# A change to a kernel

A Trainium2 kernel in raw Bass for eight cores. Each change is traced through the code before it is run; then its result is given, and at the end why.

## The inputs

From the reference program:

~~~python
kernel_name = 'mk_conv_preact_d2_conv_nchw256_b1e158'
_drawn_inputs = setup_inputs
def setup_inputs(seed: int = 0):
    np.random.seed(seed)
    _w = jnp.asarray
    def _rec_inputs():
        import jax
        import jax.numpy as jnp
        _gk = jax.random.key(seed)
        x = -0.000125 + 0.9999 * jax.random.normal(jax.random.fold_in(_gk, 1), (8, 256, 128, 128), jnp.float32)
        return x
    x = _rec_inputs()
    def _L0_conv_setup():
        import jax, jax.numpy as jnp
        import numpy as np
        HEADS = 4
        DIM_HEAD = 32
        EPS = 1e-05
        key = jax.random.key(seed)
        ks = jax.random.split(key, 4)
        B, dim, H, W = (8, 256, 128, 128)
        hidden = HEADS * DIM_HEAD
        x = jax.random.normal(ks[0], (B, dim, H, W), dtype=jnp.float32)
        qkv_w = jax.random.normal(ks[1], (3 * hidden, dim), dtype=jnp.float32) * (1.0 / np.sqrt(dim))
        conv_w = jax.random.normal(ks[2], (dim, hidden), dtype=jnp.float32) * (1.0 / np.sqrt(hidden))
        conv_b = jax.random.normal(ks[3], (dim,), dtype=jnp.float32) * 0.01
        gamma = jnp.ones((dim,), dtype=jnp.float32)
        beta = jnp.zeros((dim,), dtype=jnp.float32)
        return {'x': x, 'qkv_w': qkv_w, 'conv_w': conv_w, 'conv_b': conv_b, 'gamma': gamma, 'beta': beta}
    _L0_conv_all = _L0_conv_setup()
    _L0_conv_in = {k: v for k, v in _L0_conv_all.items() if k in ('qkv_w', 'conv_w', 'conv_b', 'gamma', 'beta', )}
    del _L0_conv_all
    def _L1_conv_setup():
        import jax, jax.numpy as jnp
        import numpy as np
        key = jax.random.key(seed)
        k1, k2, k3, k4 = jax.random.split(key, 4)
        B, C, O, H, W = (32, 256, 256, 56, 56)
        HID = max(C // 16, 8)
        x = jax.random.normal(k1, (B, C, H, W), dtype=jnp.float32)
        w_conv = jax.random.normal(k2, (O, C, 1, 1), dtype=jnp.float32) / np.sqrt(C)
        w_se1 = jax.random.normal(k3, (HID, C), dtype=jnp.float32) / np.sqrt(C)
        w_se_out = jax.random.normal(k4, (O * C, HID), dtype=jnp.float32) / np.sqrt(HID)
        return {'x': x, 'w_conv': w_conv, 'w_se1': w_se1, 'w_se_out': w_se_out}
    _L1_conv_all = _L1_conv_setup()
    _L1_conv_in = {k: v for k, v in _L1_conv_all.items() if k in ('w_conv', 'w_se1', 'w_se_out', )}
    del _L1_conv_all
    return {
        "x": x,
        "L0_conv_qkv_w": _L0_conv_in["qkv_w"],
        "L0_conv_conv_w": _L0_conv_in["conv_w"],
        "L0_conv_conv_b": _L0_conv_in["conv_b"],
        "L0_conv_gamma": _L0_conv_in["gamma"],
        "L0_conv_beta": _L0_conv_in["beta"],
        "L1_conv_w_conv": _L1_conv_in["w_conv"],
        "L1_conv_w_se1": _L1_conv_in["w_se1"],
        "L1_conv_w_se_out": _L1_conv_in["w_se_out"],
    }
def setup_inputs(seed=0):
    import zlib
    import numpy as np
    out = dict(_drawn_inputs(seed))
    spreads = {'L0_conv_gamma': (1.0, 0.6), 'L0_conv_beta': (0.0, 0.1)}
    factors = {'L0_conv_qkv_w': 8.0, 'L0_conv_conv_w': 8.0, 'L0_conv_conv_b': 8.0}
    for name, (base, spread) in spreads.items():
        noise = np.random.default_rng([zlib.crc32(name.encode()), seed]).standard_normal(out[name].shape)
        drawn = base * np.exp(spread * noise) if base else spread * noise
        out[name] = jnp.asarray(drawn.astype(out[name].dtype))
    for name, factor in factors.items():
        out[name] = (out[name] * factor).astype(out[name].dtype)
    return out
~~~

## The kernel

This version passes the check below. Parts that the changes do not touch are left out, as marked.

~~~python
import concourse.bass as bass
from concourse import mybir
from contextlib import ExitStack
F32 = mybir.dt.float32
F32R = mybir.dt.float32r
BF16 = mybir.dt.bfloat16
ALU = mybir.AluOpType
ACT = mybir.ActivationFunctionType
AXX = mybir.AxisListType.X
P = 128
HEADS, DH = 4, 32
HID = HEADS * DH
GC = 8
T = 512
NT = T // P
EPS = 1e-5
BIG = 3.0e38
PARTS = ((0, 0), (0, 1), (1, 0))
def block_program(nc, x, x_tok, qkv_t, conv_t, vecs_in, w1_t, se1_t, se_w, out):
    NCH = x.shape[0]
    NH = x.shape[2]
    N = NCH * T
    C = NH * P
    J = se1_t.shape[2]
    S1C = C + 2
    JS = P // J
    PAIRS = NCH // 2
    pieces = [(c, 2) for c in range(0, NCH - 8, 2)] + [(c, 1) for c in range(NCH - 8, NCH - 1)]
    q_dram = nc.dram_tensor("q_dram", (NCH, P, T), F32, kind="Internal").ap()
    se_dram = nc.dram_tensor("se_dram", (P, J // 2, C), F32, kind="Internal").ap()
    ctx = ExitStack()
    with ctx:
        def sb(name, shape, dtype=F32):
            return ctx.enter_context(nc.sbuf_tensor(name, shape, dtype))
        def sem(name):
            return ctx.enter_context(nc.semaphore(name))
# ... lines 37 to 46 left out
        WB = wT[:, :, 0:C]
# ... lines 48 to 61 left out
        WS = e_hl[:, :, :, :].rearrange("p t s c -> p (t s c)").rearrange("p (s h o) -> p s h o", s=2, h=NH)
        xhl = sb("xhl", [P, 2, 2, NH, T], F32R)
        qhl = sb("qhl", [P, 2, 2 * T], F32R)
        qhl_tok = qhl[:, :, :].rearrange("p u (t s c) -> p u t s c", t=NT, s=2)
        xt = sb("xt", [P, 2, NT * C])
        xt_v = xt[:, :, :].rearrange("p u (t c) -> p u t c", t=NT)
        xt_hl = sb("xt_hl", [P, NT, S1C + C], F32R)
# ... lines 69 to 77 left out
        MT = sb("MT", [P, C])
# ... lines 79 to 84 left out
        MOST = NCH - 10
        SIDE = [MOST + 2 * n for n in range(3)]
        side_mean, side_sq, side_dev, side_dd, side_d = (ctxm[:, n * len(SIDE):(n + 1) * len(SIDE)] for n in range(5))
        side_shift = ctxm[:, 32:34]
        MORE = MOST / (NCH - MOST)
# ... lines 90 to 92 left out
        DEVS, D2S, VS = (sm[:, n:n + 2, :] for n in (0, 4, 6))
        pz = bn[:, :, :, :].rearrange("p h c s -> p (h c s)")[:, 0:C]
        spread = pz[:, :].rearrange("p (h c) -> p h c", h=NH)
        bn_rest = bn[:, :, :, :].rearrange("p h c s -> p (h c s)")[:, C:]
        qs = bn_rest[:, 0:NCH]
        qinv = bn_rest[:, NCH:NCH + 2 * NT * HEADS].rearrange("p (u a) -> p u a", u=2)
        DV, NADSQ, ADSQ, DEVSQ, MEANX = NM, SVAR, D2, DEV, VAR1
        hid = convT[:, 0:4]
        sq_cols = [convT[:, 4 + NH * n:4 + NH * (n + 1)] for n in range(PAIRS)]
        se1R = gram[:, :].rearrange("p (h m) -> p h m", h=NH)
        weights = sT[:, 1, :]
        xt_flat = xt_hl[:, :, :].rearrange("p t c -> p (t c)")
        pair_slots = [xhl[:, 0, :, :, :],
                      xt_flat[:, 0:4 * T].rearrange("p (c s n) -> p c s n", c=2, s=2),
                      qhl[:, :, :].rearrange("p c (s n) -> p c s n", s=2)]
        q_pairs = [pair_slots[n % 3] for n in range(PAIRS)]
        raw_slots = [work[:, 2 * w * T:2 * (w + 1) * T].rearrange("p (c n) -> p c n", c=2) for w in (3, 0, 1)]
        raw_slots = [xt[:, 0, :].rearrange("p (c n) -> p c n", c=2), raw_slots[0],
                     xt[:, 1, :].rearrange("p (c n) -> p c n", c=2)] + raw_slots[1:]
        raw_slot = [n % 5 for n in range(PAIRS)]
        raw_use = [raw_slot[:n + 1].count(raw_slot[n]) for n in range(PAIRS)]
        q_raw = [raw_slots[raw_slot[n]] for n in range(PAIRS)]
        scratch = work[:, 4 * T:6 * T].bitcast(BF16).rearrange("p (c n) -> p c n", c=4)
        scratch_last = [wide[:, h * T:(h + 1) * T].bitcast(BF16).rearrange("p (c n) -> p c n", c=2) for h in range(NH)]
        se_0 = work[:, :].rearrange("p (j o) -> p j o", j=J)
        se_1 = [xhl[:, 1, :, :, :].rearrange("p s h n -> p (s h n)").bitcast(F32).rearrange("p (j o) -> p j o", j=J // 2),
                xt[:, :, :].rearrange("p u c -> p (u c)").rearrange("p (j o) -> p j o", j=J // 2)]
        def se_sb(h, j):
            return se_0[:, j, :] if h == 0 else se_1[j // (J // 2)][:, j % (J // 2), :]
        x1_first = xt_flat[:, 0:4 * T].rearrange("p (s h n) -> p s h n", s=2, h=NH)
        PS = ctx.enter_context(nc.psum_tensor("PS", [P, 8, T], F32))
        ps_k = [PS[:, 0, :], PS[:, 7, :]]
        ps_qc, ps_qt, ps_eT, ps_qT = PS[:, 1, :], PS[:, 2, :], PS[:, 3, :], PS[:, 4, :]
        ps_S, ps_gram = PS[:, 5, 0:S1C], PS[:, 6, 0:2 * HID]
        mix_ring = [PS[:, 2 * n:2 * n + 2, :] for n in range(4)]
        ring = [PS[:, n, :] for n in (4, 5, 6, 7)]
        ps_sT, ps_ctx = [PS[:, 3, 0:P], PS[:, 2, 0:P]], PS[:, 3, C:C + P]
        ps_mt, ps_gm = PS[:, 5, 0:C], PS[:, 3, 0:C]
        ps_wb = [PS[:, 2, 0:C], PS[:, 3, 0:C]]
        ps_gmean1, ps_dev1, ps_hid, ps_const = PS[:, 0, 0:NH], PS[:, 0, 8:8 + NH], PS[:, 0, 16:17], PS[:, 0, 24:24 + NH]
        ps_gvar1 = PS[:, 1, 0:NH]
        ps_gmean, ps_gvar = (PS[:, 4, n:n + NH] for n in (0, 8))
        ps_ymean, ps_yvar = PS[:, 4, 64:64 + NH], PS[:, 6, 2 * HID:2 * HID + NH]
        ps_ctxm = PS[:, 7, 0:P]
        ps_qbias, ps_vbias = PS[:, 4, 0:1], PS[:, 0, P:2 * P]
        x_in = [sem(f"x_in{n}") for n in range(len(pieces))]
        x_last = [sem(f"x_last{h}") for h in range(NH)]
        wqk_in, wc_in, w1_in, se1_in, vec_in = (sem(n) for n in ("wqk_in", "wc_in", "w1_in", "se1_in", "vec_in"))
        se_bounced, se_in = sem("se_bounced"), [sem(f"se_in{h}") for h in range(NH)]
        pool_step, consts = sem("pool_step"), sem("consts")
# ... lines 143 to 159 left out
        gram_ready, mu_ready, gm_ps, ymean_ps, pz_ready, yvar_ps, yvar_ready, a_ready = (
            sem(n) for n in ("gram_ready", "mu_ready", "gm_ps", "ymean_ps", "pz_ready", "yvar_ps", "yvar_ready", "a_ready"))
        q_in = [sem(f"q_in{n}") for n in range(5)]
        mixh_act, mixh_pool, mixl_ready = (sem(n) for n in ("mixh_act", "mixh_pool", "mixl_ready"))
        ring_full, ring_used, sq_done = sem("ring_full"), sem("ring_used"), sem("sq_done")
        mean1_ready, gmean1_ps, var1_ready, gvar1_ps, gvar1_ready, dev1_ready, vec1_ready = (
            sem(n) for n in ("mean1_ready", "gmean1_ps", "var1_ready", "gvar1_ps", "gvar1_ready", "dev1_ready", "vec1_ready"))
        se1r_ready, hidden_ps, hidden_exp, weights_ready = (sem(n) for n in ("se1r_ready", "hidden_ps", "hidden_exp", "weights_ready"))
        wb_ps, wb_ready, wsh_ready, ws_ready, const_ps = (
            sem(n) for n in ("wb_ps", "wb_ready", "wsh_ready", "ws_ready", "const_ps"))
        x1f_ready, x1h_ready, x1l_pool, x1l_dve, x1_used = (sem(n) for n in ("x1f_ready", "x1h_ready", "x1l_pool", "x1l_dve", "x1_used"))
        stored = sem("stored")
        SE_PIECES = 4
        SE_IN = [16 * 4, 16 * 3]
        MIXED = NH * PAIRS
        LOWS = PAIRS + 1
        WIDE = 5
        SQUARES = PAIRS - WIDE
        block = ctx.enter_context(nc.Block())
        def mix_high_ready(engine, n):
            engine.wait_ge(q_in[raw_slot[n]], 16 * raw_use[n])
            if n >= 3:
                engine.wait_ge(ring_full, NH * (n - 2))
            elif n == 0:
                engine.wait_ge(qc_ps, NCH - 1)
            elif n == 1:
                engine.wait_ge(S_ps, NCH)
            else:
                engine.wait_ge(gram_ps, NCH)
        @block.sync
        def _(sp):
            for n, (c, size) in enumerate(pieces):
                sp.dma_start(x_sb[:, c:c + size, :, :].rearrange("p c h n -> p c (h n)"),
                             x[c:c + size].rearrange("c p h n -> p c (h n)")).then_inc(x_in[n], 16)
                if n == 1:
                    sp.dma_start(wT[:, :, :], qkv_t).then_inc(wqk_in, 16)
            for h in range(NH):
                sp.dma_start(x_sb[:, NCH - 1, h, :], x[NCH - 1, :, h, :]).then_inc(x_last[h], 16)
            def load_tokens(g):
                u = g % 2
                if g >= 2:
                    sp.wait_ge(xtl_ready, g - 1)
                sp.dma_start(xt_v[:, u, :, :], x_tok[g]).then_inc(xt_in[u], 16)
            def spill(g):
                sp.wait_ge(qT_sb, g + 1)
                sp.dma_start(q_dram[g], qT[:, g % 2, :]).then_inc(q_st[g % 2], 16)
            def load_queries(n):
                if n >= 5:
                    sp.wait_ge(mixl_ready, n - 4 + LOWS - PAIRS)
                sp.dma_start(q_raw[n], q_dram[2 * n:2 * n + 2].rearrange("c p n -> p c n"))\
                  .then_inc(q_in[raw_slot[n]], 16)
            def load_se(h, k):
                js = slice(k * (J // SE_PIECES), (k + 1) * (J // SE_PIECES))
                dst = se_0 if h == 0 else xt[:, :, :].rearrange("p u c -> p (u c)").rearrange("p (j o) -> p j o", j=J // 2)
                off = 0 if h == 0 else J // 2
                sp.dma_start(dst[:, js.start - off:js.stop - off, :], se_w[h][:, js, :]).then_inc(se_in[h], 16)
            for h in range(NH):
                sp.wait_ge(x_last[h], 16)
            for g in range(2):
                load_tokens(g)
            sp.dma_start(convT[:, :], conv_t).then_inc(wc_in, 16)
            sp.dma_start(vecs[:, :, :], vecs_in).then_inc(vec_in, 16)
            sp.dma_start(w1T[:, :, :], w1_t).then_inc(w1_in, 16)
            sp.dma_start(se1T[:, :, :], se1_t).then_inc(se1_in, 16)
# ... lines 224 to 238 left out
            sp.wait_ge(eT_ps, NCH)
            load_queries(3)
            sp.wait_ge(ql_ready, NCH)
            sp.wait_ge(qT_ps, NCH)
            load_queries(4)
            spill(NCH - 1)
            for u in range(2):
                sp.wait_ge(q_st[u], 16 * (NCH // 2))
            sp.wait_ge(se_bounced, 16)
            sp.wait_ge(qc_ps, NCH)
            for n in range(5, PAIRS):
                load_queries(n)
                if n == 8:
                    sp.dma_start(se_1[0], se_dram).then_inc(se_in[1], 16)
            for low_of, h, k in ((11, 0, 3), (12, 1, 3), (13, 0, 0), (14, 0, 1), (15, 1, 2)):
                sp.wait_ge(mixl_ready, low_of + 1 + LOWS - PAIRS)
                load_se(h, k)
            sp.wait_ge(sq_done, NH * WIDE)
            load_se(0, 2)
            for n in range(NCH):
                if n < NCH - 1:
                    sp.wait_ge(ring_used, MIXED + NH * (n + 1))
                    sp.dma_start(out[n], x_sb[:, n, :, :]).then_inc(stored, 16)
                else:
                    for h in range(NH):
                        sp.wait_ge(ring_used, MIXED + NH * n + h + 1)
                        sp.dma_start(out[n, :, h, :], x_sb[:, n, h, :]).then_inc(stored, 16)
            sp.wait_ge(stored, 16 * (NCH - 1 + NH))
        @block.gpsimd
        def _(pool):
            gp = nc.gpsimd
            steps = [0]
            def step(ins):
                steps[0] += 1
                ins.then_inc(pool_step, 1)
                pool.wait_ge(pool_step, steps[0])
# ... lines 275 to 287 left out
            for g in range(2):
                pool.wait_ge(xh_ready, g + 1)
                gp.tensor_tensor(xhl[:, g, 1, :, :], x_sb[:, g, :, :], xhl[:, g, 0, :, :].bitcast(F32),
                                 ALU.subtract).then_inc(xl_ready, 1)
            halves = bn[:, 1, SIDE[0]:SIDE[0] + 2 * len(SIDE), :].rearrange("p (n c) (s k) -> p n (c s) k", c=2, k=3)
            step(gp.memset(halves[:, :, :, 0], T / 2.0))
            pool.wait_ge(shift_seen, 1)
            step(gp.tensor_scalar(side_shift[:, 0:1], bn[:, 1, 0, 1:2], 0.5, None, ALU.mult))
            pool.sem_inc(shift_ready, 1)
            pool.wait_ge(side_sums, len(SIDE))
            step(gp.tensor_tensor(side_dev, side_mean, bn[:, 1, 0, 1:2].to_broadcast([P, len(SIDE)]), ALU.subtract))
            step(gp.tensor_tensor(side_dd, side_dev, side_dev, ALU.mult))
            step(gp.tensor_scalar(side_d, side_dd, T / 2.0, None, ALU.mult))
            step(gp.tensor_tensor(halves[:, :, :, 2], side_sq[:, :, None].to_broadcast([P, len(SIDE), 4]),
                                  side_d[:, :, None].to_broadcast([P, len(SIDE), 4]), ALU.subtract))
            step(gp.tensor_copy(halves[:, :, :, 1], side_mean[:, :, None].to_broadcast([P, len(SIDE), 4])))
            pool.sem_inc(side_ready, 1)
            pool.wait_ge(xgvar_ready, 1)
            gp.tensor_tensor(RR, S1, powers[:, :], ALU.pow).then_inc(xdev_ready, 1)
            def low_tokens(g):
                pool.wait_ge(xth_ready, g + 1)
                gp.tensor_tensor(xt_hl[:, :, S1C:S1C + C], xt_v[:, g % 2, :, :], xt_hl[:, :, 0:C].bitcast(F32),
                                 ALU.subtract).then_inc(xtl_ready, 1)
            low_tokens(0)
            for g in range(NCH):
                u = g % 2
                pool.wait_ge(q_inv, g + 1)
                q4 = q_sb[:, u, :, :].rearrange("p (t e) d -> p t e d", e=HEADS)
                gp.tensor_tensor(q4, q4, qinv[:, u, :].rearrange("p (t e) -> p t e", e=HEADS)[:, :, :, None]
                                 .to_broadcast([P, NT, HEADS, DH]), ALU.mult).then_inc(qn_ready, 1)
                if g + 1 < NCH:
                    low_tokens(g + 1)
                pool.wait_ge(qh_ready, g + 1)
                gp.tensor_tensor(qhl_tok[:, u, :, 1, :], q_tok[:, u, :, :], qhl_tok[:, u, :, 0, :].bitcast(F32),
                                 ALU.subtract).then_inc(ql_ready, 1)
            def mix_high(n):
                mix_high_ready(pool, n)
                gp.tensor_copy(q_pairs[n][:, :, 0, :], q_raw[n]).then_inc(mixh_pool, 1)
            def mix_low(n):
                if n < 3:
                    pool.wait_ge(mixh_act, n + 1)
                elif n % 2 == 0:
                    pool.wait_ge(mixh_act, n // 2 + 2)
                else:
                    pool.wait_ge(mixh_pool, n // 2)
                for c in ((0, 1), (1, 2)) if n == 1 else ((0, 2),):
                    gp.tensor_tensor(q_pairs[n][:, c[0]:c[1], 1, :], q_raw[n][:, c[0]:c[1], :],
                                     q_pairs[n][:, c[0]:c[1], 0, :].bitcast(F32), ALU.subtract).then_inc(mixl_ready, 1)
                    if n == 1 and c[0] == 0:
                        pool.wait_ge(vec_in, 16)
                        pool.wait_ge(yvar_ready, 1)
                        step(gp.tensor_tensor(RS, VB, powers[:, :], ALU.pow))
                        gp.tensor_tensor(A, RS, vecs[:, 1, :], ALU.mult).then_inc(a_ready, 1)
            for n in range(3):
                mix_low(n)
            for n in range(3, PAIRS):
                if n % 2 == 1:
                    mix_high(n)
                mix_low(n)
            gp.tensor_tensor(AD, A, DELTA, ALU.mult)
            step(gp.tensor_tensor(TT, vecs[:, 0, :], DELTA, ALU.add))
            gp.tensor_tensor(MEANX, meanx[:, :], AD, ALU.add)
            gp.tensor_tensor(ADSQ, AD, AD, ALU.mult)
            step(gp.tensor_tensor(TT, vecs[:, 0, :], TT, ALU.subtract))
            gp.tensor_scalar(NADSQ, ADSQ, -1.0, None, ALU.mult)
            step(gp.tensor_tensor(CC, TT, A, ALU.mult))
            step(gp.tensor_tensor(CC, CC, vecs[:, 2, :], ALU.add))
            gp.tensor_tensor(MEAN1, CC, MEANX, ALU.add).then_inc(mean1_ready, 1)
            pool.wait_ge(se1_in, 16)
            gp.tensor_copy(se1R[:, :, :].rearrange("p h (j i) -> p (h j) i", i=JS),
                           se1T[:, :, :].rearrange("p h j -> p (h j)")[:, :, None].to_broadcast([P, NH * J, JS])).then_inc(se1r_ready, 1)
            pool.wait_ge(ring_full, NH * (PAIRS - 2))
            step(gp.tensor_copy(x1_first[:, 0, :, :], x_sb[:, 0, :, :]))
            gp.tensor_tensor(x1_first[:, 1, :, :], x_sb[:, 0, :, :], x1_first[:, 0, :, :].bitcast(F32),
                             ALU.subtract).then_inc(x1f_ready, 1)
            pool.wait_ge(gvar1_ready, 1)
# ... lines 364 to 366 left out
            def low(n, h):
                pool.wait_ge(x1h_ready, NH * (n - 1) + h + 1)
                b = (n + 1) % 2
                gp.tensor_tensor(xhl[:, b, 1, h, :], x_sb[:, n, h, :], xhl[:, b, 0, h, :].bitcast(F32),
                                 ALU.subtract).then_inc(x1l_pool, 1)
# ... lines 372 to 376 left out
        def _(act):
            sc = nc.scalar
            act.wait_ge(wqk_in, 16)
            act.wait_ge(consts, 1)
            sc.activation(sinv[:, :], ones[:, 0:1], ACT.Exp)
            sc.activation(xt_hl[:, :, C:S1C], ones[:, 0:NT * (S1C - C)].rearrange("p (t c) -> p t c", t=NT), ACT.Copy)
            def high(g):
                if g >= 2:
                    act.wait_ge(qc_ps, g - 1)
                sc.activation(xhl[:, g % 2, 0, :, :], x_sb[:, g, :, :], ACT.Copy).then_inc(xh_ready, 1)
            act.wait_ge(x_in[0], 16)
            for g in range(2):
                high(g)
            act.wait_ge(shift_ready, 1)
            for n, c in enumerate(SIDE):
                for k in range(2):
                    if c + k < NCH - 8:
                        act.wait_ge(x_in[(c + k) // 2], 16)
                    else:
                        act.wait_ge(x_in[(NCH - 8) // 2 + c + k - (NCH - 8)], 16)
                sc.activation(side_out[:, 2 * n, :, :], x_sb[:, c:c + 2, 1, :], ACT.Copy, scale=1.0 / (2 * T),
                              accum_out=side_mean[:, n:n + 1])
                sc.activation(side_out[:, 2 * n + 1, :, :], x_sb[:, c:c + 2, 1, :], ACT.Square, scale=-0.5,
                              bias=side_shift[:, 0:1], accum_out=side_sq[:, n:n + 1]).then_inc(side_sums, 1)
            act.wait_ge(xdev_ready, 1)
            for w in (1, 0):
                cols = slice(w * HID, (w + 1) * HID)
                for h in range(NH):
                    sc.activation(wqk[:, 0, h, cols], wT[:, h, cols], ACT.Copy, scale=RR[:, h:h + 1]).then_inc(wh_ready, 1)
            def exp_k(g):
                u = g % 2
                act.wait_ge(negmax_ready, g + 1)
                if g >= 2:
                    act.wait_ge(eT_ps, g - 1)
                sc.activation(e_k[:, u, :], ps_k[u], ACT.Exp, bias=shifts[:, (g + 1) % 3, 0:1]).then_inc(ek_ready, 1)
            def rescale(g):
                u = g % 2
                if g >= 2:
                    act.wait_ge(acc_done, g - 1)
                sc.activation(alpha[:, u:u + 1], shifts[:, g % 3, 0:1], ACT.Exp, scale=-1.0,
                              bias=shifts[:, (g + 1) % 3, 0:1]).then_inc(alpha_ready, 1)
            def copy_eT(g):
                act.wait_ge(eT_ps, g + 1)
                if g >= 1:
                    act.wait_ge(S_ps, g)
                sc.activation(e_hl[:, :, 0, :], ps_eT.rearrange("p (t c) -> p t c", t=NT), ACT.Copy).then_inc(eh_ready, 1)
            def high_tokens(g):
                act.wait_ge(xt_in[g % 2], 16 * (g // 2 + 1))
                if g >= 1:
                    act.wait_ge(S_ps, g)
                sc.activation(xt_hl[:, :, 0:C], xt_v[:, g % 2, :, :], ACT.Copy).then_inc(xth_ready, 1)
            def copy_qc(g):
                act.wait_ge(qc_ps, g + 1)
                if g >= 2:
                    act.wait_ge(qt_ps, g - 1)
                sc.activation(qc[:, g % 2, :], ps_qc, ACT.Identity, bias=qbias[:, 0:1]).then_inc(qc_sb, 1)
            def exp_q(g):
                act.wait_ge(q_shift, g + 1)
                sc.activation(q_sb[:, g % 2, :, :], q_sb[:, g % 2, :, :], ACT.Exp).then_inc(q_exp, 1)
            def high_q(g):
                act.wait_ge(qn_ready, g + 1)
                if g >= 2:
                    act.wait_ge(gram_ps, g - 1)
                sc.activation(qhl_tok[:, g % 2, :, 0, :], q_tok[:, g % 2, :, :], ACT.Copy).then_inc(qh_ready, 1)
            def copy_qT(g):
                act.wait_ge(qT_ps, g + 1)
                if g >= 2:
                    act.wait_ge(q_st[g % 2], 16 * (g // 2))
                sc.activation(qT[:, g % 2, :], ps_qT, ACT.Copy, accum_out=qs[:, g:g + 1]).then_inc(qT_sb, 1)
            high_tokens(0)
            act.wait_ge(qbias_ps, 1)
            sc.activation(qbias[:, :], ps_qbias, ACT.Copy).then_inc(qbias_ready, 1)
            for g in range(NCH + 1):
                if g >= 1:
# ... lines 451 to 456 left out
                    exp_k(g)
                    if g == 0:
                        act.wait_ge(qbias_ready, 1)
                    copy_qc(g)
                    rescale(g)
                if g == 1:
                    exp_q(0)
                if 1 <= g < NCH:
                    high_tokens(g)
                if g + 2 < NCH:
                    high(g + 2)
            act.wait_ge(vbias_ps, 1)
            sc.activation(vbias[:, :], ps_vbias, ACT.Copy).then_inc(vbias_ready, 1)
            def mix_high(n):
                mix_high_ready(act, n)
                sc.activation(q_pairs[n][:, :, 0, :], q_raw[n], ACT.Copy).then_inc(mixh_act, 1)
            mix_high(0)
            high_q(NCH - 1)
            act.wait_ge(sT_ps, 1)
            sc.activation(sT[:, 0, :], ps_sT[0], ACT.Copy, scale=RR[:, 0:1]).then_inc(sT_act, 1)
            copy_qT(NCH - 1)
            mix_high(1)
            act.wait_ge(mt_ps, 1)
            sc.activation(MT[:, :], ps_mt, ACT.Copy).then_inc(mt_ready, 1)
            sc.activation(MThl[:, 0, :], ps_mt, ACT.Copy).then_inc(mth_ready, 1)
            def squares(n, h):
                pairs = (2 * n, 2) if n < WIDE else (WIDE + n, 1)
                act.wait_ge(ring_used, NH * (sum(pairs) - 1) + h + 1)
                earlier = NH * n + h - (n > WIDE)
                if earlier >= 1:
                    act.wait_ge(sq_done, earlier)
                sc.activation(scratch if pairs[1] == 2 else scratch_last[h], x_sb[:, 2 * pairs[0]:2 * sum(pairs), h, :], ACT.Square,
                              scale=float(N) ** -0.5, bias=NB[:, h:h + 1], accum_out=sq_cols[n][:, h:h + 1]).then_inc(sq_done, 1)
            mix_high(2)
            mix_high(4)
            for u in range(2):
                act.wait_ge(q_st[u], 16 * (NCH // 2))
            for n in range(SQUARES):
                squares(n, 0)
                if 2 * n + 6 < PAIRS:
                    mix_high(2 * n + 6)
                squares(n, 1)
            def high_mixed(n):
                for h in range(NH):
                    if n == 1:
                        act.wait_ge(ring_full, MIXED)
                    elif n == 2:
                        act.wait_ge(wb_ps, NH)
                    elif h == 0:
                        act.wait_ge(x1_used, n - 2)
                    else:
                        act.wait_ge(ring_full, MIXED + NH * (n - 1))
                    sc.activation(xhl[:, (n + 1) % 2, 0, h, :], x_sb[:, n, h, :], ACT.Copy).then_inc(x1h_ready, 1)
            high_mixed(1)
            act.wait_ge(hidden_ps, 1)
            sc.activation(hid[:, 0:1], ps_hid, ACT.Exp, scale=-1.0).then_inc(hidden_exp, 1)
            for h in range(NH):
                act.wait_ge(wb_ps, h + 1)
                sc.activation(WS[:, 0, h, :], ps_wb[h], ACT.Copy, scale=R1[:, h:h + 1]).then_inc(wsh_ready, 1)
            for n in range(2, NCH):
                high_mixed(n)
        @block.tensor
        def _(pe):
            mm = nc.tensor.matmul
            transpose = nc.tensor.transpose
            pe.wait_ge(consts, 1)
            def warm(n, dst=ps_k[0]):
                for _ in range(n):
                    mm(dst[:, 0:P], ident[:, :], ident[:, :], start=True, stop=True)
            pe.wait_ge(xmost_ready, 1)
            mm(ps_gmean, group[:, :], CC, start=True, stop=False)
            pe.wait_ge(x_in[-1], 16)
            warm(10)
            pe.wait_ge(xstat_ready, 1)
            mm(ps_gmean, group[:, :], mv[:, 1, :, 0], start=False, stop=True).then_inc(xmean_ps, 1)
            warm(3)
            pe.wait_ge(xvar_ready, 1)
            for n in range(2):
                ins = mm(ps_gvar, group[:, :], VS[:, n, :], start=(n == 0), stop=(n == 1))
            ins.then_inc(xgvar_ps, 1)
            def project(dst, g, w):
                n = 0
                for h in range(NH):
                    if g == 0:
                        pe.wait_ge(wh_ready, NH * (1 - w) + h + 1)
                    for a, b in PARTS:
                        if g == 0 and a == 1:
                            pe.wait_ge(wl_ready, NH * (1 - w) + h + 1)
                        last = mm(dst, wqk[:, a, h, w * HID:(w + 1) * HID], xhl[:, g % 2, b, h, :],
                                  start=(n == 0), stop=(n == len(PARTS) * NH - 1))
                        n += 1
                return last
            def product_k(g):
                pe.wait_ge(xl_ready, g + 1)
                if g >= 2:
                    pe.wait_ge(ek_ready, g - 1)
                project(ps_k[g % 2], g, 1).then_inc(k_ps, 1)
            def product_q(g):
                if g >= 1:
                    pe.wait_ge(qc_sb, g)
                project(ps_qc, g, 0).then_inc(qc_ps, 1)
            def tokens_of(dst, src):
                for t in range(NT):
                    last = transpose(dst[:, t * P:(t + 1) * P], src[:, t * P:(t + 1) * P], ident[:, :])
                return last
            def transpose_k(g):
                pe.wait_ge(ek_ready, g + 1)
                if g >= 1:
                    pe.wait_ge(el_ready, g)
                tokens_of(ps_eT, e_k[:, g % 2, :]).then_inc(eT_ps, 1)
            def transpose_q(g):
                pe.wait_ge(qc_sb, g + 1)
                if g >= 1:
                    pe.wait_ge(q_shift, g)
                tokens_of(ps_qt, qc[:, g % 2, :]).then_inc(qt_ps, 1)
            def transpose_back(g):
                pe.wait_ge(qn_ready, g + 1)
                if g >= 1:
                    pe.wait_ge(qT_sb, g)
                for t in range(NT):
                    last = transpose(ps_qT[:, t * P:(t + 1) * P], q_tok[:, g % 2, t, :], ident[:, :])
                last.then_inc(qT_ps, 1)
            def product_S(g):
                pe.wait_ge(el_ready, g + 1)
                pe.wait_ge(xtl_ready, g + 1)
                if g >= 1:
                    pe.wait_ge(acc_done, g)
                for t in range(NT):
                    high, low = xt_hl[:, t, 0:S1C], xt_hl[:, t, S1C:S1C + C]
                    mm(ps_S, e_hl[:, t, 0, :], high, start=(t == 0), stop=False)
                    mm(ps_S[:, 0:C], e_hl[:, t, 0, :], low, start=False, stop=False)
                    last = mm(ps_S, e_hl[:, t, 1, :], high, start=False, stop=(t == NT - 1))
                last.then_inc(S_ps, 1)
            def gram_matrix(g):
                pe.wait_ge(ql_ready, g + 1)
                for t in range(NT):
                    last = mm(ps_gram, qhl_tok[:, g % 2, t, 0, :],
                              qhl_tok[:, g % 2, t, :, :].rearrange("p s c -> p (s c)"),
                              start=(g == 0 and t == 0), stop=(g == NCH - 1 and t == NT - 1))
                last.then_inc(gram_ps, 1)
            warm(6)
            for g in range(NCH):
# ... lines 599 to 601 left out
                if g == 0:
                    pe.wait_ge(mr_ready, 1)
                    for h in range(NH):
                        ins = mm(ps_qbias, wT[:, h, 0:HID], MR[:, h:h + 1], start=(h == 0), stop=(h == NH - 1))
                    ins.then_inc(qbias_ps, 1)
                if g >= 2:
# ... lines 608 to 622 left out
            for h in range(NH):
                ins = mm(ps_vbias, spread[:, h, :], wT[:, h, 2 * HID:3 * HID], start=(h == 0), stop=(h == NH - 1))
            ins.then_inc(vbias_ps, 1)
            product_S(NCH - 1)
# ... lines 627 to 630 left out
            ins.then_inc(sT_ps, 1)
            transpose_back(NCH - 1)
            pe.wait_ge(vbias_ready, 1)
            warm(1)
            pe.wait_ge(sT_act, 1)
            pe.wait_ge(sT_dve, 1)
            for h in range(NH):
                ins = mm(ps_ctx, sT[:, h, :], wT[:, h, 2 * HID:3 * HID], start=(h == 0), stop=(h == NH - 1))
            ins.then_inc(ctx_ps, 1)
            gram_matrix(NCH - 1)
            warm(1)
            pe.wait_ge(wc_in, 16)
            pe.wait_ge(ctxm_ready, 1)
            mm(ps_mt, ctxm[:, :], convT[:, :], start=True, stop=True).then_inc(mt_ps, 1)
            def mixed(n):
                pe.wait_ge(mixl_ready, n + 1 if n == 0 else n + 1 + LOWS - PAIRS)
                for h in range(NH):
                    if n >= 2:
                        pe.wait_ge(ring_used, NH * (n - 2) + h + 1)
                    for c in range(2):
                        for m, (a, b) in enumerate(PARTS):
                            last = mm(mix_ring[n % 2 * NH + h][:, c, :], MThl[:, a, h * P:(h + 1) * P],
                                      q_pairs[n][:, c, b, :], start=(m == 0), stop=(m == len(PARTS) - 1))
                    last.then_inc(ring_full, 1)
            pe.wait_ge(qc_sb, NCH)
            pe.wait_ge(q_shift, NCH)
            warm(2)
            pe.wait_ge(mt_ready, 1)
            pe.wait_ge(gram_ready, 1)
            mm(ps_gm, gram_q[:, :], MT[:, :], start=True, stop=True).then_inc(gm_ps, 1)
            pe.wait_ge(mu_ready, 1)
            for h in range(NH):
                ins = mm(ps_ymean[:, h:h + 1], MT[:, h * P:(h + 1) * P], mu[:, 1:2], start=True, stop=True)
            ins.then_inc(ymean_ps, 1)
            pe.wait_ge(pz_ready, 1)
            for h in range(NH):
                ins = mm(ps_yvar[:, h:h + 1], pz[:, h * P:(h + 1) * P], ones[:, 0:1], start=True, stop=True)
            ins.then_inc(yvar_ps, 1)
            for n in range(PAIRS):
                if n == 0:
                    pe.wait_ge(mtl_ready, 1)
# ... lines 672 to 675 left out
            pe.wait_ge(ring_used, MIXED - 3)
            mm(ps_gmean1, group[:, :], MEAN1, start=True, stop=True).then_inc(gmean1_ps, 1)
            mm(ps_gvar1, group[:, :], NADSQ, start=True, stop=False)
            pe.wait_ge(w1_in, 16)
            pe.wait_ge(ring_used, MIXED - 2)
            for h in range(NH):
                mm(ps_wb[h], ident[:, :], w1T[:, h, :], start=True, stop=False)
            for n in range(SQUARES):
                if n == SQUARES - 1:
                    pe.wait_ge(vec1_ready, 1)
                    mm(ps_gvar1, group[:, :], DEVSQ, start=False, stop=False)
                    pe.wait_ge(ring_used, MIXED)
                    warm(2, ring[3])
                pe.wait_ge(sq_done, NH * (n + 1))
                ins = mm(ps_gvar1, group[:, :], sq_cols[n], start=False, stop=(n == SQUARES - 1))
            ins.then_inc(gvar1_ps, 1)
            warm(2, ring[3])
            pe.wait_ge(se1r_ready, 1)
            pe.wait_ge(dev1_ready, 1)
            for h in range(NH):
                ins = mm(ps_hid, se1R[:, h, :], DV[:, h:h + 1], start=(h == 0), stop=(h == NH - 1))
            ins.then_inc(hidden_ps, 1)
            warm(1, ring[3])
            pe.wait_ge(weights_ready, 1)
            for h in range(NH):
                pe.wait_ge(se_in[h], SE_IN[h])
                for v in range(P // (4 * JS)):
                    for q in range(4):
                        ins = mm(ps_wb[h][32 * q:32 * (q + 1), :], weights[:, 32 * v:32 * (v + 1)],
                                 se_sb(h, 4 * q + v), start=False, stop=(v == 3))
                ins.then_inc(wb_ps, 1)
            for n in range(NCH):
                parts = x1_first if n == 0 else xhl[:, (n + 1) % 2, :, :, :]
                for o in range(NH):
                    pe.wait_ge(ring_used, MIXED + NH * (n - 2) + o + 1)
# ... lines 711 to 713 left out
                for h, o in order:
# ... lines 715 to 717 left out
                    elif h == 0 or n == 1:
                        pe.wait_ge(x1l_pool, n + (n > 1) + h)
                    else:
                        pe.wait_ge(x1l_dve, n - 1)
                    for m, (a, b) in enumerate(PARTS):
                        last = mm(ring[n % 2 * NH + o], WS[:, a, h, o * P:(o + 1) * P], parts[:, b, h, :],
                                  start=(h == 0 and m == 0), stop=(h == NH - 1 and m == len(PARTS) - 1))
                    if h == NH - 1:
                        last.then_inc(ring_full, 1)
                    elif o == NH - 1 and n > 0:
                        last.then_inc(x1_used, 1)
                if n == 0:
                    pe.wait_ge(wb_ready, NH)
# ... lines 731 to 736 left out
        def _(dve):
            v_ = nc.vector
            def low(g):
                dve.wait_ge(xh_ready, g + 1)
                v_.tensor_tensor(xhl[:, g % 2, 1, :, :], x_sb[:, g, :, :], xhl[:, g % 2, 0, :, :].bitcast(F32),
                                 ALU.subtract).then_inc(xl_ready, 1)
# ... lines 743 to 800 left out
            def maximum_k(g):
                u = g % 2
                dve.wait_ge(k_ps, g + 1)
                v_.tensor_reduce(shifts[:, g % 3, 1:2], ps_k[u], axis=AXX, op=ALU.max, negate=True)
                dve.drain()
                if g >= 2:
                    dve.wait_ge(alpha_ready, g - 1)
                v_.tensor_reduce(shifts[:, (g + 1) % 3, 0:1], shifts[:, g % 3, :], axis=AXX, op=ALU.min)\
                  .then_inc(negmax_ready, 1)
            def shift_q(g):
                u = g % 2
                dve.wait_ge(qt_ps, g + 1)
                q4 = ps_qt.rearrange("p (t e d) -> p t e d", t=NT, d=DH)
                qm4 = qm[:, :].rearrange("p (t e) -> p t e", e=HEADS)
                v_.tensor_reduce(qm4, q4, axis=AXX, op=ALU.max)
                dve.drain()
                if g >= 2:
                    dve.wait_ge(qT_ps, g - 1)
                    dve.wait_ge(ql_ready, g - 1)
                v_.tensor_tensor(q_sb[:, u, :, :].rearrange("p (t e) d -> p t e d", e=HEADS), q4,
                                 qm4[:, :, :, None].to_broadcast([P, NT, HEADS, DH]), ALU.subtract).then_inc(q_shift, 1)
            def sums_q(g):
                u = g % 2
                dve.wait_ge(q_exp, g + 1)
                v_.tensor_reduce(qsum[:, :], q_sb[:, u, :, :], axis=AXX, op=ALU.add)
                dve.drain()
                if g >= 2:
                    dve.wait_ge(qn_ready, g - 1)
                v_.reciprocal(qinv[:, u, :], qsum[:, :]).then_inc(q_inv, 1)
            def accumulate(g):
                u = g % 2
                dve.wait_ge(S_ps, g + 1)
                dve.wait_ge(alpha_ready, g + 1)
                v_.scalar_tensor_tensor(acc[:, :], acc[:, :], alpha[:, u:u + 1], ps_S, ALU.mult, ALU.add)\
                  .then_inc(acc_done, 1)
            def low_e(g):
                dve.wait_ge(eh_ready, g + 1)
                v_.tensor_tensor(e_hl[:, :, 1, :], ps_eT.rearrange("p (t c) -> p t c", t=NT),
                                 e_hl[:, :, 0, :].bitcast(F32), ALU.subtract).then_inc(el_ready, 1)
# ... lines 840 to 877 left out
            dve.wait_ge(gm_ps, 1)
            v_.scalar_tensor_tensor(pz[:, :], ps_gm, 1.0 / N, MT[:, :], ALU.mult, ALU.mult).then_inc(pz_ready, 1)
            dve.wait_ge(ymean_ps, 1)
            v_.tensor_copy(DELTA, ps_ymean)
# ... lines 882 to 890 left out
            def add_mixed(n):
                for h in range(NH):
                    dve.wait_ge(ring_full, NH * n + h + 1)
                    v_.scalar_tensor_tensor(x_sb[:, 2 * n:2 * n + 2, h, :], mix_ring[n % 2 * NH + h], A[:, h:h + 1],
                                            x_sb[:, 2 * n:2 * n + 2, h, :], ALU.mult, ALU.add).then_inc(ring_used, 1)
# ... lines 896 to 921 left out
            for n in range(NCH):
# ... lines 923 to 930 left out
                for o in range(NH):
                    dve.wait_ge(ring_full, MIXED + NH * n + o + 1)
                    v_.scalar_tensor_tensor(x_sb[:, n, o, :], ring[n % 2 * NH + o], DD[:, o:o + 1], x_sb[:, n, o, :],
                                            ALU.add, ALU.add).then_inc(ring_used, 1)
def kernel(x, L0_conv_qkv_w, L0_conv_conv_w, L0_conv_conv_b, L0_conv_gamma, L0_conv_beta,
# ... lines 936 to 940 left out
    B, C, H, W = x.shape
    N, NH = H * W, C // P
    NCH = N // T
# ... lines 944 to 946 left out
    J = np.asarray(L1_conv_w_se1).shape[0]
# ... lines 948 to 963 left out
    ins = [nc.dram_tensor(name, a.shape, mybir.dt.from_np(a.dtype), kind="ExternalInput").ap()
           for name, a in maps[0].items()]
    out = nc.dram_tensor("x2", maps[0]["x"].shape, F32, kind="ExternalOutput").ap()
# ... lines 967 to 971 left out
~~~

## The check

Each version is built for the chip and then run in the instruction-level simulator with its race detector on. The run must end, and the outputs must be finite and agree with the reference within bounds. A version can fail by a data race, a semaphore race, a deadlock, NaN or inf, wrong values, a read of memory that it has not written, or a refusal by the build. The simulator fills memory that was never written with NaN and refuses most reads of bytes that still belong to an earlier tile. The race detector takes semaphore waits and drains, with what follows from them, as order. Queue order serves between TensorE's matmuls and transposes, except in the row-tile case below; on another engine it does not order a compute instruction's write after an earlier compute instruction's read, whatever the distance. It also counts as data races, when nothing orders them, two engines on one PSUM bank and 32-partition quadrant, reads included; two matmuls from different row tiles of one tiling mode into one bank and quadrant; and two Pool instructions in which different Q7 cores both read or both write the same 16 partitions, the cores being counted from each operand's start partition. A wait on an engine's compute instruction covers its earlier compute instructions. Most reads of SBUF or PSUM bytes last written under another tensor's name are refused, padding included.

## Change 1, to the kernel above

~~~diff
--- before.py
+++ after.py
@@ -105,7 +105,9 @@
         pair_slots = [xhl[:, 0, :, :, :],
                       xt_flat[:, 0:4 * T].rearrange("p (c s n) -> p c s n", c=2, s=2),
                       qhl[:, :, :].rearrange("p c (s n) -> p c s n", s=2)]
-        q_pairs = [pair_slots[n % 3] for n in range(PAIRS)]
+        NATIVE = (5, 10)
+        SPLIT = [n for n in range(PAIRS) if n not in NATIVE]
+        q_pairs = [pair_slots[k % 3] for k in range(len(SPLIT))]
         raw_slots = [work[:, 2 * w * T:2 * (w + 1) * T].rearrange("p (c n) -> p c n", c=2) for w in (3, 0, 1)]
         raw_slots = [xt[:, 0, :].rearrange("p (c n) -> p c n", c=2), raw_slots[0],
                      xt[:, 1, :].rearrange("p (c n) -> p c n", c=2)] + raw_slots[1:]
@@ -172,14 +174,15 @@
         SE_PIECES = 4
         SE_IN = [16 * 4, 16 * 3]
         MIXED = NH * PAIRS
-        LOWS = PAIRS + 1
+        def lows(n):
+            return SPLIT.index(n) + 1 + (n >= 1)
         WIDE = 5
         SQUARES = PAIRS - WIDE
         block = ctx.enter_context(nc.Block())
         def mix_high_ready(engine, n):
-            engine.wait_ge(q_in[raw_slot[n]], 16 * raw_use[n])
+            engine.wait_ge(q_in[raw_slot[SPLIT[n]]], 16 * raw_use[SPLIT[n]])
             if n >= 3:
-                engine.wait_ge(ring_full, NH * (n - 2))
+                engine.wait_ge(ring_full, NH * (SPLIT[n - 3] + 1))
             elif n == 0:
                 engine.wait_ge(qc_ps, NCH - 1)
             elif n == 1:
@@ -205,7 +208,10 @@
                 sp.dma_start(q_dram[g], qT[:, g % 2, :]).then_inc(q_st[g % 2], 16)
             def load_queries(n):
                 if n >= 5:
-                    sp.wait_ge(mixl_ready, n - 4 + LOWS - PAIRS)
+                    if n - 5 in NATIVE:
+                        sp.wait_ge(ring_full, NH * (n - 4))
+                    else:
+                        sp.wait_ge(mixl_ready, lows(n - 5))
                 sp.dma_start(q_raw[n], q_dram[2 * n:2 * n + 2].rearrange("c p n -> p c n"))\
                   .then_inc(q_in[raw_slot[n]], 16)
             def load_se(h, k):
@@ -251,7 +257,7 @@
                 if n == 8:
                     sp.dma_start(se_1[0], se_dram).then_inc(se_in[1], 16)
             for low_of, h, k in ((11, 0, 3), (12, 1, 3), (13, 0, 0), (14, 0, 1), (15, 1, 2)):
-                sp.wait_ge(mixl_ready, low_of + 1 + LOWS - PAIRS)
+                sp.wait_ge(mixl_ready, lows(low_of))
                 load_se(h, k)
             sp.wait_ge(sq_done, NH * WIDE)
             load_se(0, 2)
@@ -322,7 +328,7 @@
                                  ALU.subtract).then_inc(ql_ready, 1)
             def mix_high(n):
                 mix_high_ready(pool, n)
-                gp.tensor_copy(q_pairs[n][:, :, 0, :], q_raw[n]).then_inc(mixh_pool, 1)
+                gp.tensor_copy(q_pairs[n][:, :, 0, :], q_raw[SPLIT[n]]).then_inc(mixh_pool, 1)
             def mix_low(n):
                 if n < 3:
                     pool.wait_ge(mixh_act, n + 1)
@@ -331,7 +337,7 @@
                 else:
                     pool.wait_ge(mixh_pool, n // 2)
                 for c in ((0, 1), (1, 2)) if n == 1 else ((0, 2),):
-                    gp.tensor_tensor(q_pairs[n][:, c[0]:c[1], 1, :], q_raw[n][:, c[0]:c[1], :],
+                    gp.tensor_tensor(q_pairs[n][:, c[0]:c[1], 1, :], q_raw[SPLIT[n]][:, c[0]:c[1], :],
                                      q_pairs[n][:, c[0]:c[1], 0, :].bitcast(F32), ALU.subtract).then_inc(mixl_ready, 1)
                     if n == 1 and c[0] == 0:
                         pool.wait_ge(vec_in, 16)
@@ -340,7 +346,7 @@
                         gp.tensor_tensor(A, RS, vecs[:, 1, :], ALU.mult).then_inc(a_ready, 1)
             for n in range(3):
                 mix_low(n)
-            for n in range(3, PAIRS):
+            for n in range(3, len(SPLIT)):
                 if n % 2 == 1:
                     mix_high(n)
                 mix_low(n)
@@ -469,7 +475,7 @@
             sc.activation(vbias[:, :], ps_vbias, ACT.Copy).then_inc(vbias_ready, 1)
             def mix_high(n):
                 mix_high_ready(act, n)
-                sc.activation(q_pairs[n][:, :, 0, :], q_raw[n], ACT.Copy).then_inc(mixh_act, 1)
+                sc.activation(q_pairs[n][:, :, 0, :], q_raw[SPLIT[n]], ACT.Copy).then_inc(mixh_act, 1)
             mix_high(0)
             high_q(NCH - 1)
             act.wait_ge(sT_ps, 1)
@@ -493,7 +499,7 @@
                 act.wait_ge(q_st[u], 16 * (NCH // 2))
             for n in range(SQUARES):
                 squares(n, 0)
-                if 2 * n + 6 < PAIRS:
+                if 2 * n + 6 < len(SPLIT):
                     mix_high(2 * n + 6)
                 squares(n, 1)
             def high_mixed(n):
@@ -643,14 +649,21 @@
             pe.wait_ge(ctxm_ready, 1)
             mm(ps_mt, ctxm[:, :], convT[:, :], start=True, stop=True).then_inc(mt_ps, 1)
             def mixed(n):
-                pe.wait_ge(mixl_ready, n + 1 if n == 0 else n + 1 + LOWS - PAIRS)
+                if n in NATIVE:
+                    pe.wait_ge(q_in[raw_slot[n]], 16 * raw_use[n])
+                else:
+                    pe.wait_ge(mixl_ready, lows(n))
                 for h in range(NH):
                     if n >= 2:
                         pe.wait_ge(ring_used, NH * (n - 2) + h + 1)
                     for c in range(2):
+                        if n in NATIVE:
+                            last = mm(mix_ring[n % 2 * NH + h][:, c, :], MT[:, h * P:(h + 1) * P], q_raw[n][:, c, :],
+                                      start=True, stop=True)
+                            continue
                         for m, (a, b) in enumerate(PARTS):
                             last = mm(mix_ring[n % 2 * NH + h][:, c, :], MThl[:, a, h * P:(h + 1) * P],
-                                      q_pairs[n][:, c, b, :], start=(m == 0), stop=(m == len(PARTS) - 1))
+                                      q_pairs[SPLIT.index(n)][:, c, b, :], start=(m == 0), stop=(m == len(PARTS) - 1))
                     last.then_inc(ring_full, 1)
             pe.wait_ge(qc_sb, NCH)
             pe.wait_ge(q_shift, NCH)
~~~

### Trace

1. The hunks in order:
   - `NATIVE = (5, 10)`, `SPLIT` and a shorter `q_pairs`, now indexed by position k in `SPLIT`. This touches the three pair slots `xhl[:,0]`, `xt_flat[0:4T]` and `qhl`.
   - `LOWS` becomes `lows(n)`, a count on `mixl_ready`.
   - `mix_high_ready` takes k, with new counts on `q_in` and `ring_full`.
   - `load_queries` waits on `ring_full` where the slot's former pair is native, else on `mixl_ready`.
   - The `load_se` loop waits on `lows(low_of)`.
   - Pool `mix_high`, `mix_low` and their loop use k up to `len(SPLIT)`.
   - ACT `mix_high` and the `squares` loop bound change likewise.
   - PE `mixed(n)` gains a native branch: `MT` times `q_raw[n]`, one matmul per bank.

2. Numbers. N = 16384, T = 512, so NCH = 32, PAIRS = 16, NH = 2, MIXED = 32. `SPLIT` = 0,1,2,3,4,6,7,8,9,11,12,13,14,15, which is 14 entries, so k runs 0..13. Pair 6 is k=5, pair 11 is k=9, pair 12 is k=10 and pair 15 is k=13.

3. Does `lows` agree with the increments? Pool increments `mixl_ready` once per k, twice at k=1. After k=0 it is 1, after k=1 it is 3, after k=4 it is 6, after k=13 it is 15. `lows(0)`=1, `lows(1)`=1+1+1=3, `lows(4)`=6, `lows(15)`=13+1+1=15. These match, and only Pool increments it.

4. Do `mixh_act` and `mixh_pool` still match? ACT does k=0,1,2,4, then `2*n + 6 < 14` gives 6,8,10,12. Pool waits `n // 2 + 2` at even k: k=4 needs 4, k=12 needs 8, and ACT makes exactly 8. At odd k, Pool's own highs give k=3→1 and k=13→6. All closed.

5. Is the native operand legal and written? `raw_slot` of 5 and 10 is 0, which is `xt[:,0]`, an F32 tensor; `MT` is F32 as well. The moving side has 512 columns and the output is one 2 KiB bank of `mix_ring`, within the limit of one bank per matmul that the Trainium skill's PSUM page states. `start=True, stop=True` overwrites. `MT` is written by ACT before `mt_ready`, on which PE waits before `ps_gm`. The load is awaited through `q_in[0]`: `raw_use[5]`=2 gives 32, `raw_use[10]`=3 gives 48.

6. Can two loads feed `q_in[0]` at once? Load 5 waits `mixl_ready` 1, which follows ACT's wait on 16. Load 10 has n-5=5 in `NATIVE`, so it waits `ring_full` 2*6=12, the end of `mixed(5)`. Load 15 waits 2*11=22, the end of `mixed(10)`. Each load therefore starts after the previous one was awaited and used. The same lines close overwriting `xt[:,0]` under PE's reads.

7. Could SP stall for ever at load 10? It needs `mixed(5)`, which needs loads 0..5, lows through pair 4 and `ring_used` from pair 3. All those loads are already issued. Load 15 needs `mixed(10)`, with load 10 already issued. ACT's k=12 waits `ring_full` 2*(11+1)=24, so `mixed(11)`; that needs k=9 from Pool, which itself waits `ring_full` 2*(8+1)=18 and load 11. ACT has produced k=8 and k=10 by then: `squares(2,0)` waits `ring_used` 11, that is pair 5. No cycle appears.

8. Do the SE loads still follow the last use of each raw slot? J = 16, so each piece is 4*256 = 1024 columns, the width of one raw slot. Piece (0,3) goes to `work` w=3, slot 1, last pair 11; `lows(11)`=11. Piece (1,3) goes to `xt[:,1]`, slot 2, last pair 12. Pieces (0,0) and (0,1) go to slots 3 and 4, last pairs 13 and 14. Piece (1,2) goes to `xt[:,0]`, last pair 15, which is split. Closed.

9. Reuse of pair slots among pairs: k takes slot k % 3, and `mix_high_ready` waits `ring_full` `NH * (SPLIT[n - 3] + 1)`. k=3 waits 2, k=5 waits 6, k=8 waits 2*(6+1)=14 (k=5 is pair 6), k=13 waits 2*(12+1)=26 (k=10 is pair 12). Each is the end of the slot's former user. Closed among pairs.

10. Who takes the slots after the last pair? Slot 0, `xhl[:,0]`, is last used at k=12, pair 14. `high_mixed(1)` writes it after `ring_full` MIXED = 32, so that is covered. Slot 1, `xt_flat[:, 0:4 * T]`, is also `x1_first`. Its next writer is Pool: `pool.wait_ge(ring_full, NH * (PAIRS - 2))`, then `gp.tensor_copy(x1_first[:, 0, :, :], x_sb[:, 0, :, :])`.

11. What does that wait cover? The count is 2*14 = 28, the end of `mixed(13)`. Under the old `n % 3`, slot 1 held pairs 1,4,7,10,13, so 28 was exact. Now slot 1 holds k = 1,4,7,10,13, that is pairs 1, 4, 8, 12 and 15. `mixed(15)` reads `q_pairs[13]`, the same bytes, and raises `ring_full` only to 31 and 32.

12. Does another line order Pool after `mixed(15)`? After `mix_low(13)` Pool runs the `AD`, `TT`, `CC` and `MEAN1` chain with its own `pool_step` waits, waits `se1_in`, writes `se1R`, then waits `ring_full` 28. `se1_in` comes from an early load. None of these comes from PE's last two pairs; `gvar1_ready` is awaited only after the writes. In the reverse direction, PE enters `mixed(15)` on `mixl_ready` 15, signalled before the copy, and on `ring_used` 27 and 28. Nothing there waits for or holds off the copy.

13. So Pool's two writes to `x1_first` and PE's reads of pair 15's high and low halves in `xt_hl` are unordered. If Pool goes first, pair 15 is mixed from chunk 0 of `x_sb` as well. The bytes overlap entirely: both are columns 0..4T of `xt_flat`.

14. Weighing: the counts, loads, native matmuls and SE pieces close. The unchanged wait of 28 no longer covers slot 1's last reader, because dropping two pairs shifted pair 15 into it. The missing order exists on every schedule, so the race detector should report it; wrong values in the last two chunks would be only a consequence. The forecast is a data race between Pool's `x1_first` writes and `mixed(15)`.

Verdict before the run: it fails with a data race (chance of passing: 4 in 100).

### Result

The version failed with a data race.

~~~text
RaceCondition: Single-core race (core 0)
WRITE(xt_hl) without proper synchronization with prior op READ(xt_hl) which is PE instruction #1500, but this WRITE is only synchronized with PE instructions through #1479.
Prior Instruction I-3700 :  PE Matmult out=[dt.float32@PS_set+3072:[[4096, 128], [1, 512]]] in=[dt.float32r@xt_hl_set:[[2056, 128], [1, 512]], dt.float32r@wqk_set+384:[[1024, 128], [1, 128]]] start_tensor_calc=False stop_tensor_calc=True tile_size=(128, 128) tile_position=(0, 0) 
Current Instruction I-635 :  PL TensorCopy wait:S[ring_full]>=28 out=[dt.float32r@xt_hl_set:[[2056, 128], [1, 1024]]] in=[dt.float32@x_sb_set:[[32768, 128], [1, 1024]]]  update:S[pool_step]++1
~~~

## Trying a fix

Step 11 found it. PE #1500 is the ninth matmul of `mixed(15)`, writing bank 6 (`PS_set+3072`); #1479, reached through `ring_full` 28, ends `mixed(13)`. Pool's `x1_first` writes need `mixed(15)` finished, count 32. Raising that wait leaves the slot rotation unchanged.

~~~diff
--- before.py
+++ after.py
@@ -363,5 +363,5 @@
             gp.tensor_copy(se1R[:, :, :].rearrange("p h (j i) -> p (h j) i", i=JS),
                            se1T[:, :, :].rearrange("p h j -> p (h j)")[:, :, None].to_broadcast([P, NH * J, JS])).then_inc(se1r_ready, 1)
-            pool.wait_ge(ring_full, NH * (PAIRS - 2))
+            pool.wait_ge(ring_full, MIXED)
             step(gp.tensor_copy(x1_first[:, 0, :, :], x_sb[:, 0, :, :]))
             gp.tensor_tensor(x1_first[:, 1, :, :], x_sb[:, 0, :, :], x1_first[:, 0, :, :].bitcast(F32),
~~~

`MIXED` is 32, the last increment of `mixed(15)`, so both Pool writes into `xt_flat` follow all reads of slot 1. `mixed(15)` needs only `mixl_ready` 15 and `ring_used` 28, and later `ring_full` increments should need `x1f_ready`, so no deadlock or semaphore race is seen in printed lines. The remaining risk is in left-out lines: a later writer of `qhl` or `MT`, or a DVE wait on Pool between the last mixed pairs. Chance of passing: 88 in 100.

The patched version passed the check.

The run confirms that waiting for `MIXED` leaves no race, deadlock or wrong value in the simulator; it was not run on a chip. The patch cures the fault, since 32 is exactly the end of slot 1's last reader. It gives up Pool's splitting of chunk 0 during the last two pairs. Swapping the slots behind `xt_flat` and `qhl`, with their first waits, may be another place to mend; it was not run and rests on later writers of `qhl` in left-out lines. The forecast's `x1f_ready` remark guesses at left-out lines.

## Why change 1 failed

The deciding rule is in the Trainium skill's architecture page: engines run in parallel, and only a semaphore orders one after another. In the passing kernel slot 1 held pairs 1, 4, 7, 10 and 13, so the wait for the end of `mixed(13)` covered the last of them exactly.

A chip could be harmed too: Pool may overwrite pair 15 before PE reads it (not run).

The trace in hindsight. Steps 11 and 12 decided it, and they hold.

Step 7 is false in one number: k=9 "itself waits `ring_full` 2*(8+1)=18". `SPLIT[6]` is 7, so the wait is 2*(7+1) = 16, the end of `mixed(7)`. The absence of a cycle is unaffected.

The patched version keeps the native matmuls, the loads and the `lows` counts, so its pass agrees with what steps 3 to 9 conclude of those. Step 13's wrong values were never seen in a run.

To carry over. When a change adds, removes or reorders members of a rotation of buffers, list the last user of each slot again and compare it with every fixed wait that lets a later writer take that slot, including waits the diff leaves alone.
